# A change to a kernel

A Trainium2 kernel in raw Bass for eight cores. Each change is traced through the code before it is run; then its result is given, and at the end why.

## The reference

~~~python
import numpy as np
import jax
import jax.numpy as jnp
def _softmax(x, axis=-1):
    return jax.nn.softmax(x, axis=axis)
def _gelu(x):
    return jax.nn.gelu(x, approximate=True)
def _silu(x):
    return jax.nn.silu(x)
def _sigmoid(x):
    return jax.nn.sigmoid(x)
def _layernorm(x, axis=-1, eps=1e-5):
    m = jnp.mean(x, axis=axis, keepdims=True)
    v = jnp.var(x, axis=axis, keepdims=True)
    return (x - m) / jnp.sqrt(v + eps)
def _scatter_add(tgt, idx, src, axis=0):
    return tgt.at[idx].add(src)
def _segment_sum(src, seg, n):
    return jax.ops.segment_sum(src, seg, n)
kernel_name = 'mk_adj_resnorm_d1_adj_128_955b45'
def setup_inputs(seed: int = 0):
    np.random.seed(seed)
    _w = jnp.asarray
    def _rec_inputs():
        import jax
        import jax.numpy as jnp
        _gk = jax.random.key(seed)
        x = -0.000929 + 1 * jax.random.normal(jax.random.fold_in(_gk, 1), (8192, 128), jnp.float32)
        _w = (1.0 + jnp.arange(8192, dtype=jnp.float32)) ** -0.5
        _w = _w / _w.mean()
        _pij = jnp.clip(0.000976562 * _w[:, None] * _w[None, :], 0.0, 1.0)
        _a = jax.random.uniform(jax.random.fold_in(_gk, 2), (8192, 8192)) < _pij
        adj = _a.astype(jnp.int32)
        return x, adj
    x, adj = _rec_inputs()
    def _L0_gnn_setup():
        import jax, jax.numpy as jnp
        import numpy as np
        NEG_INF = -1000000000.0
        key = jax.random.key(seed)
        k1, k2, k3, k4 = jax.random.split(key, 4)
        N, Fin, Fout = (8192, 128, 128)
        h = jax.random.normal(k1, (N, Fin), dtype=jnp.float32)
        adj = jax.random.randint(k2, (N, N), 0, 2, dtype=jnp.int32)
        W = jax.random.normal(k3, (Fin, Fout), dtype=jnp.float32) * (1.0 / np.sqrt(Fin))
        a = jax.random.normal(k4, (2 * Fout,), dtype=jnp.float32) * (1.0 / np.sqrt(2 * Fout))
        return {'h': h, 'adj': adj, 'W': W, 'a': a}
    _L0_gnn_all = _L0_gnn_setup()
    _L0_gnn_in = {k: v for k, v in _L0_gnn_all.items() if k in ('W', 'a', )}
    del _L0_gnn_all
    return {
        "x": x,
        "adj": adj,
        "L0_gnn_W": _L0_gnn_in["W"],
        "L0_gnn_a": _L0_gnn_in["a"],
    }
def reference(x, adj, L0_gnn_W, L0_gnn_a):
    import jax
    import jax.numpy as jnp
    def _L0_gnn_ref(h, adj, W, a):
        import jax, jax.numpy as jnp
        import numpy as np
        NEG_INF = -1000000000.0
        Fout = W.shape[1]
        Wh = h @ W
        a1, a2 = (a[:Fout], a[Fout:])
        s_key = Wh @ a1
        s_qry = Wh @ a2
        e = jax.nn.leaky_relu(s_qry[:, None] + s_key[None, :], negative_slope=0.2)
        scores = jnp.where(adj > 0, e, jnp.float32(NEG_INF))
        attention = jax.nn.softmax(scores, axis=1)
        h_prime = attention @ Wh
        return jax.nn.elu(h_prime)
    x = _layernorm(x + _L0_gnn_ref(x, adj, L0_gnn_W, L0_gnn_a), axis=-1)
    return x
_drawn_inputs = setup_inputs
def setup_inputs(seed=0):
    import zlib
    import numpy as np
    out = dict(_drawn_inputs(seed))
    spreads = {}
    factors = {}
    for name, (base, spread) in spreads.items():
        noise = np.random.default_rng([zlib.crc32(name.encode()), seed]).standard_normal(out[name].shape)
        drawn = base * np.exp(spread * noise) if base else spread * noise
        out[name] = jnp.asarray(drawn.astype(out[name].dtype))
    for name, factor in factors.items():
        out[name] = (out[name] * factor).astype(out[name].dtype)
    return out
~~~

## The kernel

This version passes the check below.

~~~python
from contextlib import ExitStack
import concourse.bass as bass
from concourse import mybir
CORES = 8
P = 128
N = 8192
D = 128
E = D + 1
NQ = N // CORES
HQ = NQ // 2
T = NQ // P
NB = N // P
CHUNKS = [T, 8, 12, 12, 12, 12]
START = [sum(CHUNKS[:c]) for c in range(len(CHUNKS))]
END = [START[c] + CHUNKS[c] for c in range(len(CHUNKS))]
NC = len(CHUNKS)
BIG = max(CHUNKS[1:])
X_PIECES = [(0, 0, 4, -1), (0, 4, 8, -1), (1, 0, 4, 6), (1, 4, 8, 7)]
X_PIECES += [(2, 4 * k, 4 * k + 4, 9 + 2 * k) for k in range(3)]
X_PIECES += [(c, 4 * k, 4 * k + 4, START[c] - 10 + 2 * k) for c in range(3, NC) for k in range(3)]
X_FIRST = {START[c] + lo: k for k, (c, lo, hi, before) in enumerate(X_PIECES)}
X_COUNT = [sum(piece[0] <= c for piece in X_PIECES) for c in range(NC)]
DOT_SLOTS = 8
EXP_LAG = 1
MERGE_LAG = 6
ADJ_SLOTS = 12
MASK_SLOTS = 8
W_SLOTS = 14
HALVED = [0, 1, NB - 1]
TAIL = 8
UNITS = [(0, 3), (3, 5), (5, 7), (7, 8)]
NU = len(UNITS)
STORE_ORDER = [0, 1, 2, 3]
TRANSPOSE_LAG = 4
PROJECT_LAG = {3: 8, 2: 8, 1: 7}
WARM = (5, 3, 7)
SLOPE = 0.8
OPEN = 2.0 ** 96
FLOOR = -82.0
LIMIT = 2.0 ** 95
EPS = 1e-5
TINY = 2.0 ** -100
SCORE_AFTER = {5: [2, 3]}
SCORE_AFTER.update({X_PIECES[k][3]: [k] for k in range(X_COUNT[1], len(X_PIECES))})
ARGS_AFTER = {6: 1}
ARGS_AFTER.update({X_PIECES[X_COUNT[c] - 1][3] + 1: c for c in range(2, NC)})
MERGE_AFTER = {END[c] + MERGE_LAG - 1: c for c in range(1, NC - 1)}
def build(nc, x, xT, adjT, W, WTa, out):
    F32, BF16, I32 = mybir.dt.float32, mybir.dt.bfloat16, mybir.dt.int32
    ALU, ACT, AX = mybir.AluOpType, mybir.ActivationFunctionType, mybir.AxisListType
    ctx = ExitStack()
    with ctx:
        def sb(name, shape, dt=F32):
            return ctx.enter_context(nc.sbuf_tensor(name, shape, dt))
        def sem(name):
            return ctx.enter_context(nc.semaphore(name))
        ident = sb("ident", [P, P])
        ones = sb("ones", [P, P])
        over_n = sb("over_n", [P, P])
        minus_half = sb("minus_half", [P, 3])
        wa_t = sb("wa_t", [P, D + 2])
        w_in = sb("w_in", [P, D])
        k_key = sb("k_key", [P, D])
        k_qry = sb("k_qry", [P, P])
        s_t = sb("s_t", [P, T, P])
        xq_t = s_t[:, :, :].rearrange("p t q -> p (t q)")
        xs = [sb("x_own", [P, T, D])] + [sb(f"x_ring{i}", [P, BIG, D]) for i in range(2)]
        zs = [sb("z_own", [P, T, E])] + [sb(f"z_ring{i}", [P, BIG, E]) for i in range(2)]
        xk = [xs[0 if c == 0 else 1 + c % 2] for c in range(NC)]
        z = [zs[0 if c == 0 else 1 + c % 2] for c in range(NC)]
        dot = sb("dot", [P, DOT_SLOTS, D])
        sk = sb("sk", [P, NB])
        sk_max = sb("sk_max", [P, NC])
        kmax = sb("kmax", [P, NC])
        g_bias = sb("g_bias", [P, 1])
        b_arg = sb("b_arg", [P, NB])
        u_arg = sb("u_arg", [P, NB])
        f_arg = sb("f_arg", [P, NC])
        u = sb("u", [P, NB])
        f = sb("f", [P, NC])
        r = sb("r", [P, NQ])
        adj = sb("adj", [P, ADJ_SLOTS, NQ], I32)
        mask = sb("mask", [P, MASK_SLOTS, NQ], BF16)
        wts = sb("wts", [P, W_SLOTS, NQ])
        x_acc = sb("x_acc", [P, 4, D])
        x_sum = sb("x_sum", [P, D])
        x_mean = sb("x_mean", [P, E])
        x_less1 = sb("x_less1", [P, T, D])
        merged = sb("merged", [P, T, E])
        s = sb("s", [P, T, E])
        rden = sb("rden", [P, T])
        h_scaled = sb("h_scaled", [P, T, D])
        e = sb("exp_h", [P, T, D])
        o = e
        y = sb("y", [P, T, D])
        stats = sb("stats", [P, T, 6])
        mean_var = sb("mean_var", [P, T, 2])
        var_eps = sb("var_eps", [P, T])
        rstd = sb("rstd", [P, T])
        shift = sb("shift", [P, T])
        acc_a = ctx.enter_context(nc.psum_tensor("acc_a", [P, 4, 512], F32))
        acc_b = ctx.enter_context(nc.psum_tensor("acc_b", [P, 3, 512], F32))
        spare = ctx.enter_context(nc.psum_tensor("spare", [P, 512], F32))
        in_a = [(NC - 1 - c) % 2 == 0 for c in range(NC)]
        warm_ps = (acc_a if in_a[0] else acc_b)[:, 0, 0:P]
        k_qry_ps = (acc_a if in_a[0] else acc_b)[:, 2, 0:P]
        sq_ps = [(acc_a if in_a[1] else acc_b)[:, half, :] for half in range(2)]
        k_key_ps = spare[:, 0:D]
        x_mean_ps = spare[:, 0:D]
        st_ps = [acc_b[:, i, 0:3 * P].rearrange("p (t d) -> p t d", d=P) for i in range(2)]
        h_ps = [bank[:, 0:3 * D].rearrange("p (t d) -> p t d", d=D) for bank in (acc_b[:, 2, :], spare)]
        def place(c, t):
            if in_a[c]:
                return next((n, t - lo) for n, (lo, hi) in enumerate(UNITS) if lo <= t < hi)
            return t // 3, t % 3
        def acc(c, t):
            bank, k = place(c, t)
            return (acc_a if in_a[c] else acc_b)[:, bank, k * E:(k + 1) * E]
        def chunk_of(i):
            return next(c for c in range(NC) if i < END[c])
        def parts_of(c):
            flat = merged[:, :, :].rearrange("p t e -> p (t e)")
            six = flat[:, 0:6 * E].rearrange("p (k n) -> p k n", k=2)
            four = flat[:, 3 * E:7 * E].rearrange("p (k n) -> p k n", k=2)
            if in_a[c]:
                return [(flat[:, 0:3 * E], acc_a[:, 0, 0:3 * E]), (four, acc_a[:, 1:3, 0:2 * E]),
                        (flat[:, 7 * E:8 * E], acc_a[:, 3, 0:E])]
            return [(six, acc_b[:, 0:2, 0:3 * E]), (flat[:, 6 * E:8 * E], acc_b[:, 2, 0:2 * E])]
        s_wa = sem("wT_and_a_loaded")
        s_w = sem("w_loaded")
        s_xq = [sem(f"xT_half{half}_loaded") for half in range(2)]
        s_x = [sem(f"x_piece{k}_loaded") for k in range(len(X_PIECES))]
        s_adj = [sem(f"adj_loaded{i}") for i in range(ADJ_SLOTS)]
        s_ones = sem("ones_ready")
        s_const = sem("constants_ready")
        s_kk = sem("k_key_in_psum")
        s_kq = sem("k_qry_in_psum")
        s_kqc = sem("k_qry_copied")
        s_sq = sem("query_scores_in_psum")
        s_dots = sem("chunks_scored")
        s_sk = sem("key_blocks_scored")
        s_kmax = sem("kmax_ready")
        s_g = sem("g_bias_ready")
        s_arg = sem("exponents_ready")
        s_bu = sem("b_u_f_ready")
        s_re = sem("r_exponentials_ready")
        s_r = sem("r_ready")
        s_z = sem("pieces_of_z_ready")
        s_xa = sem("chunks_of_x_summed")
        s_mask_half = sem("first_halves_of_masks_ready")
        s_mask = sem("masks_ready")
        s_wts_half = sem("first_halves_of_weight_blocks_ready")
        s_wts = sem("weight_blocks_ready")
        s_used = sem("weight_blocks_used")
        s_merge = sem("chunks_merged")
        s_xs = sem("x_sum_ready")
        s_xl = sem("x_less1_ready")
        s_xm = sem("x_mean_in_psum")
        s_xt = sem("x_mean_ready")
        s_base = sem("earlier_sums_ready")
        s_acc = sem("units_summed")
        s_s = sem("units_of_sums_ready")
        s_stp = sem("transposed_sums_in_psum")
        s_st = sem("transposed_sums_copied")
        s_h = sem("h_in_psum")
        s_pos = sem("positive_parts_ready")
        s_rd = sem("rden_ready")
        s_hc = sem("h_scaled")
        s_exp = sem("exp_ready")
        s_y = sem("y_ready")
        s_stats = sem("statistics_ready")
        s_var = sem("variances_ready")
        s_rstd = sem("rstd_ready")
        s_shift = sem("shifts_of_large_units_ready")
        s_o = [sem(f"out_of_unit{n}_ready") for n in range(NU)]
        s_out = sem("out_stored")
        s_dve = sem("vector_steps")
        s_pool = sem("gpsimd_steps")
        block = ctx.enter_context(nc.Block())
        @block.sync
        def _(sp):
            sp.dma_start(wa_t[:, :], WTa).then_inc(s_wa, 16)
            def load_x(k):
                c, lo, hi, _ = X_PIECES[k]
                if c >= 3:
                    sp.wait_ge(s_dots, c - 1)
                    sp.wait_ge(s_z, X_COUNT[c - 2])
                    sp.wait_ge(s_xa, c - 1)
                rows = x[START[c] * P:END[c] * P, :].rearrange("(p b) d -> p b d", p=P)
                sp.dma_start(xk[c][:, lo:hi, :], rows[:, lo:hi, :]).then_inc(s_x[k], 16)
            load_x(0)
            load_x(1)
            for half in range(2):
                q = slice(half * HQ, half * HQ + HQ)
                sp.dma_start(xq_t[:, q], xT[:, q]).then_inc(s_xq[half], 16)
            for i in range(NB):
                for k, (_, _, _, before) in enumerate(X_PIECES):
                    if before == i:
                        load_x(k)
                if i == NB // 2:
                    sp.dma_start(w_in[:, :], W).then_inc(s_w, 16)
                if i == ADJ_SLOTS:
                    sp.wait_ge(s_wts, 1)
                if i >= ADJ_SLOTS:
                    sp.wait_ge(s_mask, i - ADJ_SLOTS + 1)
                sp.dma_start(adj[:, i % ADJ_SLOTS, :], adjT[i, :, :]).then_inc(s_adj[i % ADJ_SLOTS], 16)
            rows = out.rearrange("(p t) d -> p t d", t=T)
            for n, (lo, hi) in sorted(enumerate(UNITS), key=lambda unit: STORE_ORDER.index(unit[0])):
                sp.wait_ge(s_o[n], 1)
                sp.dma_start(rows[:, lo:hi, :], o[:, lo:hi, :]).then_inc(s_out, 16)
            sp.wait_ge(s_out, 16 * NU)
        @block.gpsimd
        def _(pool):
            steps = [0]
            def after(ins):
                steps[0] += 1
                ins.then_inc(s_pool, 1)
                pool.wait_ge(s_pool, steps[0])
            after(nc.gpsimd.memset(ident[:, :], 0.0))
            nc.gpsimd.affine_select(out=ident[:, :], in_=ident[:, :], compare_op=ALU.not_equal, fill=1.0, base=0,
                                    pattern=[[-1, P]], channel_multiplier=1).then_inc(s_const, 1)
            nc.gpsimd.memset(over_n[:, :], 1.0 / N)
            nc.gpsimd.memset(x_acc[:, :, :], 0.0)
            nc.gpsimd.memset(x_mean[:, D:E], TINY)
            nc.gpsimd.memset(minus_half[:, :], -0.5).then_inc(s_const, 1)
            pool.wait_ge(s_const, 2)
            def sum_x(c):
                for lo in range(0, CHUNKS[c], 4):
                    add = nc.gpsimd.tensor_tensor(x_acc[:, :, :], x_acc[:, :, :], xk[c][:, lo:lo + 4, :], ALU.add)
                    if lo + 4 < CHUNKS[c]:
                        after(add)
                add.then_inc(s_xa, 1)
                pool.wait_ge(s_xa, c + 1)
            for c in range(NC):
                pool.wait_ge(s_dots, c + 1)
                nc.gpsimd.partition_all_reduce(kmax[:, c:c + 1], sk_max[:, c:c + 1], P,
                                               bass.bass_isa.ReduceOp.max).then_inc(s_kmax, 1)
                pool.wait_ge(s_bu, c + 1)
                for k in range(X_COUNT[c - 1] if c else 0, X_COUNT[c]):
                    _, lo, hi, _ = X_PIECES[k]
                    pool.wait_ge(s_x[k], 16)
                    nc.gpsimd.tensor_tensor(z[c][:, lo:hi, 0:D], xk[c][:, lo:hi, :],
                                            z[c][:, lo:hi, D:E].to_broadcast([P, hi - lo, D]), ALU.mult).then_inc(s_z, 1)
                sum_x(c)
            after(nc.gpsimd.tensor_tensor(x_acc[:, 0:2, :], x_acc[:, 0:2, :], x_acc[:, 2:4, :], ALU.add))
            nc.gpsimd.tensor_tensor(x_sum[:, :], x_acc[:, 0, :], x_acc[:, 1, :], ALU.add).then_inc(s_xs, 1)
            nc.gpsimd.tensor_scalar(x_less1[:, :, :], xk[0][:, :, :], -1.0, None, ALU.add).then_inc(s_xl, 1)
            for n, (lo, hi) in enumerate(UNITS):
                pool.wait_ge(s_var, n + 1)
                nc.gpsimd.tensor_tensor(rstd[:, lo:hi], var_eps[:, lo:hi], minus_half[:, 0:hi - lo], ALU.pow)\
                    .then_inc(s_rstd, 1)
        @block.scalar
        def _(act):
            act.wait_ge(s_ones, 1)
            nc.scalar.activation(f[:, 0:1], ones[:, 0:1], ACT.Exp)
            act.wait_ge(s_kq, 1)
            nc.scalar.activation(k_qry[:, :], k_qry_ps, ACT.Copy).then_inc(s_kqc, 1)
            def masks(i, lo=0, hi=NQ):
                act.wait_ge(s_adj[i % ADJ_SLOTS], 16 * (i // ADJ_SLOTS) + 16)
                if i >= MASK_SLOTS:
                    act.wait_ge(s_wts, i - MASK_SLOTS + 1)
                return nc.scalar.activation(mask[:, i % MASK_SLOTS, lo:hi], adj[:, i % ADJ_SLOTS, lo:hi],
                                            ACT.Relu, scale=OPEN)
            def exponentials(c):
                n, cols = CHUNKS[c], slice(START[c], END[c])
                act.wait_ge(s_arg, c + 1)
                if c >= 3:
                    act.wait_ge(s_used, END[c - 2])
                nc.scalar.activation(u[:, cols], u_arg[:, cols], ACT.Exp, scale=-SLOPE)
                if c >= 1:
                    nc.scalar.activation(f[:, c:c + 1], f_arg[:, c:c + 1], ACT.Exp)
                nc.scalar.activation(z[c][:, 0:n, D], b_arg[:, cols], ACT.Exp).then_inc(s_bu, 1)
            for half in range(2):
                q = slice(half * HQ, half * HQ + HQ)
                act.wait_ge(s_sq, half + 1)
                act.wait_ge(s_g, 1)
                nc.scalar.activation(r[:, q], sq_ps[half], ACT.Exp, scale=SLOPE, bias=g_bias[:, :]).then_inc(s_re, 1)
                if half == 0:
                    exponentials(0)
                else:
                    masks(0, HQ, NQ).then_inc(s_mask, 1)
            for i in range(1, NB):
                if i in HALVED:
                    masks(i, 0, HQ).then_inc(s_mask_half, 1)
                    masks(i, HQ, NQ).then_inc(s_mask, 1)
                else:
                    masks(i).then_inc(s_mask, 1)
                if i - EXP_LAG in ARGS_AFTER:
                    exponentials(ARGS_AFTER[i - EXP_LAG])
                if i == END[0] + MERGE_LAG - 1:
                    act.wait_ge(s_used, END[0])
                    for m, sums in parts_of(0):
                        last = nc.scalar.activation(m, sums, ACT.Copy)
                    last.then_inc(s_merge, 1)
            def copy_transposed(n):
                lo, hi = UNITS[n]
                act.wait_ge(s_stp, n + 1)
                nc.scalar.activation(s_t[:, lo:hi, :], st_ps[n % 2][:, 0:hi - lo, :], ACT.Copy).then_inc(s_st, 1)
            def exp_h(n):
                lo, hi = UNITS[n]
                act.wait_ge(s_hc, n + 1)
                nc.scalar.activation(e[:, lo:hi, :], h_scaled[:, lo:hi, :], ACT.Exp).then_inc(s_exp, 1)
            def normalise_unit(n):
                lo, hi = UNITS[n]
                act.wait_ge(s_shift, n + 1)
                for t in range(lo, hi):
                    last = nc.scalar.activation(o[:, t, :], y[:, t, :], ACT.Identity, scale=rstd[:, t:t + 1],
                                                bias=shift[:, t:t + 1])
                last.then_inc(s_o[n], 1)
            copy_transposed(0)
            exp_h(0)
            copy_transposed(1)
            exp_h(1)
            normalise_unit(0)
            copy_transposed(2)
            copy_transposed(3)
            exp_h(2)
            exp_h(3)
            normalise_unit(1)
        @block.vector
        def _(dve):
            steps = [0]
            def after(ins):
                steps[0] += 1
                ins.then_inc(s_dve, 1)
                dve.wait_ge(s_dve, steps[0])
            nc.vector.memset(ones[:, :], 1.0).then_inc(s_ones, 1)
            dve.wait_ge(s_kk, 1)
            after(nc.vector.tensor_copy(k_key[:, :], k_key_ps))
            def score(k):
                c, lo, hi, _ = X_PIECES[k]
                dve.wait_ge(s_x[k], 16)
                for j in range(START[c] + lo, START[c] + hi):
                    if j >= DOT_SLOTS:
                        dve.wait_ge(s_sk, j - DOT_SLOTS + 1)
                    nc.vector.scalar_tensor_tensor(
                        out=dot[:, j % DOT_SLOTS, :], in0=xk[c][:, j - START[c], :], scalar=1.0, in1=k_key[:, :],
                        op0=ALU.mult, op1=ALU.mult, accum_out=sk[:, j:j + 1]).then_inc(s_sk, 1)
                if hi == CHUNKS[c]:
                    dve.wait_ge(s_sk, END[c])
                    nc.vector.reduce_max(sk_max[:, c:c + 1], sk[:, 0:END[c]], AX.X).then_inc(s_dots, 1)
            def exponents(c):
                cols = slice(START[c], END[c])
                dve.wait_ge(s_kmax, c + 1)
                if c == 0:
                    nc.vector.tensor_scalar(g_bias[:, :], kmax[:, 0:1], SLOPE, None, ALU.mult).then_inc(s_g, 1)
                else:
                    nc.vector.tensor_tensor(f_arg[:, c:c + 1], kmax[:, c - 1:c], kmax[:, c:c + 1], ALU.subtract)
                nc.vector.tensor_scalar(u_arg[:, cols], sk[:, cols], kmax[:, 0:1], FLOOR, ALU.subtract, ALU.max)
                nc.vector.tensor_scalar(b_arg[:, cols], sk[:, cols], kmax[:, c:c + 1], None, ALU.subtract)\
                    .then_inc(s_arg, 1)
            def weights(i, lo=0, hi=NQ):
                if i >= W_SLOTS and lo == 0:
                    dve.wait_ge(s_used, i - W_SLOTS + 1)
                return nc.vector.scalar_tensor_tensor(
                    out=wts[:, i % W_SLOTS, lo:hi], in0=r[:, lo:hi], scalar=u[:, i:i + 1],
                    in1=mask[:, i % MASK_SLOTS, lo:hi], op0=ALU.max, op1=ALU.min)
            def half_weights(i, half):
                if half == 1:
                    dve.wait_ge(s_mask, i + 1)
                elif i > 0:
                    dve.wait_ge(s_mask_half, HALVED.index(i))
                weights(i, half * HQ, half * HQ + HQ).then_inc((s_wts_half, s_wts)[half], 1)
            def merge(c):
                dve.wait_ge(s_used, END[c])
                dve.wait_ge(s_merge, c)
                for m, sums in parts_of(c):
                    last = nc.vector.scalar_tensor_tensor(out=m, in0=m, scalar=f[:, c:c + 1], in1=sums,
                                                          op0=ALU.mult, op1=ALU.add)
                last.then_inc(s_merge, 1)
            score(0)
            score(1)
            exponents(0)
            dve.wait_ge(s_adj[0], 16)
            after(nc.vector.tensor_scalar(mask[:, 0, 0:HQ], adj[:, 0, 0:HQ], OPEN, 0.0, ALU.mult, ALU.max))
            for half in range(2):
                q = slice(half * HQ, half * HQ + HQ)
                dve.wait_ge(s_re, half + 1)
                nc.vector.tensor_scalar(r[:, q], r[:, q], LIMIT, None, ALU.min).then_inc(s_r, 1)
                dve.wait_ge(s_r, half + 1)
                dve.wait_ge(s_bu, 1)
                half_weights(0, half)
            chunk = 0
            for i in range(NB):
                if chunk_of(i) != chunk:
                    chunk = chunk_of(i)
                    dve.wait_ge(s_bu, chunk + 1)
                if i in HALVED:
                    if i >= 1:
                        half_weights(i, 0)
                        half_weights(i, 1)
                else:
                    dve.wait_ge(s_mask, i + 1)
                    weights(i).then_inc(s_wts, 1)
                for k in SCORE_AFTER.get(i, []):
                    score(k)
                if i in ARGS_AFTER:
                    exponents(ARGS_AFTER[i])
                if i in MERGE_AFTER:
                    merge(MERGE_AFTER[i])
            dve.wait_ge(s_xm, 1)
            nc.vector.tensor_scalar(x_mean[:, 0:D], x_mean_ps, TINY, None, ALU.mult).then_inc(s_xt, 1)
            dve.wait_ge(s_xt, 1)
            dve.wait_ge(s_merge, NC - 1)
            nc.vector.scalar_tensor_tensor(out=merged[:, :, :], in0=merged[:, :, :], scalar=f[:, NC - 1:NC],
                                           in1=x_mean[:, :].unsqueeze(1).to_broadcast([P, T, E]),
                                           op0=ALU.mult, op1=ALU.add).then_inc(s_base, 1)
            dve.wait_ge(s_base, 1)
            def sums(n):
                lo, hi = UNITS[n]
                dve.wait_ge(s_acc, n + 1)
                nc.vector.tensor_tensor(s[:, lo:hi, :], merged[:, lo:hi, :],
                                        acc_a[:, n, 0:(hi - lo) * E].rearrange("p (t e) -> p t e", e=E), ALU.add)\
                    .then_inc(s_s, 1)
                dve.wait_ge(s_s, n + 1)
                nc.vector.reciprocal(rden[:, lo:hi], s[:, lo:hi, D]).then_inc(s_rd, 1)
            def scale_h(n):
                lo, hi = UNITS[n]
                dve.wait_ge(s_h, n + 1)
                dve.wait_ge(s_rd, n + 1)
                h = h_ps[n % 2][:, 0:hi - lo, :]
                if hi - lo == 1:
                    last = nc.vector.tensor_scalar(h_scaled[:, lo, :], h[:, 0, :], rden[:, lo:hi], None, ALU.mult)
                else:
                    last = nc.vector.tensor_tensor(h_scaled[:, lo:hi, :], h,
                                                   rden[:, lo:hi].unsqueeze(2).to_broadcast([P, hi - lo, D]), ALU.mult)
                last.then_inc(s_hc, 1)
            def positive(n):
                lo, hi = UNITS[n]
                dve.wait_ge(s_hc, n + 1)
                dve.wait_ge(s_xl, 1)
                nc.vector.scalar_tensor_tensor(out=y[:, lo:hi, :], in0=h_scaled[:, lo:hi, :], scalar=0.0,
                                               in1=x_less1[:, lo:hi, :], op0=ALU.max, op1=ALU.add).then_inc(s_pos, 1)
            def residual(n):
                lo, hi = UNITS[n]
                dve.wait_ge(s_pos, n + 1)
                dve.wait_ge(s_exp, n + 1)
                nc.vector.scalar_tensor_tensor(out=y[:, lo:hi, :], in0=e[:, lo:hi, :], scalar=1.0,
                                               in1=y[:, lo:hi, :], op0=ALU.min, op1=ALU.add).then_inc(s_y, 1)
            def statistics(n):
                lo, hi = UNITS[n]
                dve.wait_ge(s_y, n + 1)
                for t in range(lo, hi):
                    last = nc.vector.bn_stats(stats[:, t, :], y[:, t, :])
                last.then_inc(s_stats, 1)
            def variance(n):
                lo, hi = UNITS[n]
                dve.wait_ge(s_stats, n + 1)
                for t in range(lo, hi):
                    last = nc.vector.bn_aggr(mean_var[:, t, :], stats[:, t, :])
                after(last)
                nc.vector.tensor_scalar(var_eps[:, lo:hi], mean_var[:, lo:hi, 1], EPS, None, ALU.add).then_inc(s_var, 1)
            def shift_unit(n):
                lo, hi = UNITS[n]
                dve.wait_ge(s_rstd, n + 1)
                nc.vector.scalar_tensor_tensor(out=shift[:, lo:hi], in0=mean_var[:, lo:hi, 0], scalar=-1.0,
                                               in1=rstd[:, lo:hi], op0=ALU.mult, op1=ALU.mult).then_inc(s_shift, 1)
            def normalise(n):
                lo, hi = UNITS[n]
                dve.wait_ge(s_rstd, n + 1)
                for t in range(lo, hi):
                    last = nc.vector.tensor_scalar(o[:, t, :], y[:, t, :], mean_var[:, t, 0:1], rstd[:, t:t + 1],
                                                   ALU.subtract, ALU.mult)
                last.then_inc(s_o[n], 1)
            sums(0)
            scale_h(0)
            positive(0)
            residual(0)
            sums(1)
            statistics(0)
            variance(0)
            scale_h(1)
            positive(1)
            shift_unit(0)
            residual(1)
            statistics(1)
            sums(2)
            variance(1)
            sums(3)
            scale_h(2)
            positive(2)
            shift_unit(1)
            scale_h(3)
            residual(2)
            positive(3)
            residual(3)
            statistics(2)
            statistics(3)
            variance(2)
            variance(3)
            normalise(2)
            normalise(3)
        @block.tensor
        def _(pe):
            def keep_warm(n):
                for _ in range(n):
                    nc.tensor.matmul(warm_ps, ones[:, :], ones[:, :], start=True, stop=True)
            pe.wait_ge(s_ones, 1)
            keep_warm(WARM[0])
            w_t = wa_t[:, 0:D]
            pe.wait_ge(s_wa, 16)
            nc.tensor.matmul(k_key_ps, wa_t[:, D:D + 1].to_broadcast([P, P]), w_t, start=True, stop=True)\
                .then_inc(s_kk, 1)
            nc.tensor.matmul(k_qry_ps, w_t, wa_t[:, D + 1:D + 2].to_broadcast([P, P]), start=True, stop=True)\
                .then_inc(s_kq, 1)
            keep_warm(WARM[1])
            pe.wait_ge(s_kqc, 1)
            for half in range(2):
                pe.wait_ge(s_xq[half], 16)
                nc.tensor.matmul(sq_ps[half], k_qry[:, :], xq_t[:, half * HQ:half * HQ + HQ],
                                 start=True, stop=True).then_inc(s_sq, 1)
            keep_warm(WARM[2])
            def product(c, i, t):
                return nc.tensor.matmul(acc(c, t), wts[:, i % W_SLOTS, t * P:(t + 1) * P], z[c][:, i - START[c], :],
                                        start=i == START[c] and place(c, t)[1] == 0, stop=i == END[c] - 1,
                                        skip_group_check=True)
            def wait_for_weights(i, t):
                if i in HALVED and t == 0:
                    pe.wait_ge(s_wts_half, HALVED.index(i) + 1)
                elif t == (T // 2 if i in HALVED else 0):
                    pe.wait_ge(s_wts, i + 1)
            def wait_for_z(i):
                if i in X_FIRST:
                    pe.wait_ge(s_z, X_FIRST[i] + 1)
            for i in range(NB - TAIL):
                c = chunk_of(i)
                wait_for_z(i)
                if i == START[c]:
                    if c >= 2:
                        pe.wait_ge(s_merge, c - 1)
                    if c == 1:
                        pe.wait_ge(s_re, 2)
                for t in range(T):
                    wait_for_weights(i, t)
                    last = product(c, i, t)
                last.then_inc(s_used, 1)
            pe.wait_ge(s_xs, 1)
            nc.tensor.matmul(x_mean_ps, over_n[:, :], x_sum[:, :], start=True, stop=True).then_inc(s_xm, 1)
            def transposes(n):
                lo, hi = UNITS[n]
                pe.wait_ge(s_s, n + 1)
                if n == 0:
                    pe.wait_ge(s_merge, NC - 1)
                if n >= 2:
                    pe.wait_ge(s_st, n - 1)
                for t in range(lo, hi):
                    last = nc.tensor.transpose(st_ps[n % 2][:, t - lo, :], s[:, t, 0:D], ident[:, :])
                last.then_inc(s_stp, 1)
            def project(n):
                lo, hi = UNITS[n]
                pe.wait_ge(s_st, n + 1)
                pe.wait_ge(s_w, 16)
                if n >= 2:
                    pe.wait_ge(s_hc, n - 1)
                for t in range(lo, hi):
                    last = nc.tensor.matmul(h_ps[n % 2][:, t - lo, :], s_t[:, t, :], w_in[:, :],
                                            start=True, stop=True)
                last.then_inc(s_h, 1)
            at = {}
            for n, (lo, hi) in enumerate(UNITS):
                at.setdefault(min(hi * TAIL + TRANSPOSE_LAG, T * TAIL) - 1, []).append((transposes, n))
                at.setdefault(min(hi * TAIL + PROJECT_LAG[hi - lo], T * TAIL) - 1, []).append((project, n))
            for k in range(T * TAIL):
                t, i = k // TAIL, NB - TAIL + k % TAIL
                if t == 0:
                    wait_for_z(i)
                wait_for_weights(i, t)
                last = product(NC - 1, i, t)
                if i == NB - 1 and t + 1 in [hi for _, hi in UNITS]:
                    last.then_inc(s_acc, 1)
                for step, n in at.get(k, []):
                    step(n)
def kernel(x, adj, L0_gnn_W, L0_gnn_a):
    import numpy as np
    import concourse.bacc as bacc
    from concourse.bass_utils import run_bass_kernel_spmd
    x, adj, W, a = (np.asarray(v) for v in (x, adj, L0_gnn_W, L0_gnn_a))
    def key_order(core):
        return (np.arange(N) + core * NQ) % N
    def blocks(adj_own, order):
        by_query = adj_own.reshape(P, T, N).transpose(1, 0, 2).reshape(NQ, N)
        by_key = by_query.T[order]
        parts = [by_key[START[c] * P:END[c] * P].reshape(P, CHUNKS[c], NQ).transpose(1, 0, 2) for c in range(NC)]
        return np.ascontiguousarray(np.concatenate(parts))
    maps = []
    for core in range(CORES):
        own = slice(core * NQ, (core + 1) * NQ)
        order = key_order(core)
        maps.append({
            "x": np.ascontiguousarray(x[order]),
            "xT": np.ascontiguousarray(x[own].reshape(P, T, D).transpose(2, 1, 0).reshape(D, NQ)),
            "adjT": blocks(adj[own], order),
            "W": np.ascontiguousarray(W),
            "WTa": np.ascontiguousarray(np.concatenate([W.T, a.reshape(2, D).T], axis=1)),
        })
    nc = bacc.Bacc("TRN2", target_bir_lowering=False, num_devices=1)
    args = [nc.dram_tensor(k, v.shape, mybir.dt.from_np(v.dtype), kind="ExternalInput").ap()
            for k, v in maps[0].items()]
    out = nc.dram_tensor("out", (NQ, D), mybir.dt.float32, kind="ExternalOutput").ap()
    build(nc, *args, out)
    results = run_bass_kernel_spmd(nc, maps, core_ids=list(range(CORES))).results
    return np.concatenate([results[core]["out"] for core in range(CORES)])
~~~

## The check

Each version is built for the chip and then run in the instruction-level simulator with its race detector on. The run must end, and the outputs must be finite and agree with the reference within bounds. A version can fail by a data race, a semaphore race, a deadlock, NaN or inf, wrong values, a read of memory that it has not written, or a refusal by the build. The simulator fills memory that was never written with NaN and refuses most reads of bytes that still belong to an earlier tile. The race detector takes semaphore waits and drains, with what follows from them, as order. Queue order serves between TensorE's matmuls and transposes, except in the row-tile case below; on another engine it does not order a compute instruction's write after an earlier compute instruction's read, whatever the distance. It also counts as data races, when nothing orders them, two engines on one PSUM bank and 32-partition quadrant, reads included; two matmuls from different row tiles of one tiling mode into one bank and quadrant; and two Pool instructions in which different Q7 cores both read or both write the same 16 partitions, the cores being counted from each operand's start partition. A wait on an engine's compute instruction covers its earlier compute instructions. Most reads of SBUF or PSUM bytes last written under another tensor's name are refused, padding included.

## Change 1, to the kernel above

~~~diff
--- before.py
+++ after.py
@@ -10,18 +10,16 @@
 HQ = NQ // 2
 T = NQ // P
 NB = N // P
-CHUNKS = [T, 8, 12, 12, 12, 12]
+CHUNKS = [T, 8, 12, 16, 20]
 START = [sum(CHUNKS[:c]) for c in range(len(CHUNKS))]
 END = [START[c] + CHUNKS[c] for c in range(len(CHUNKS))]
 NC = len(CHUNKS)
-BIG = max(CHUNKS[1:])
-X_PIECES = [(0, 0, 4, -1), (0, 4, 8, -1), (1, 0, 4, 6), (1, 4, 8, 7)]
-X_PIECES += [(2, 4 * k, 4 * k + 4, 9 + 2 * k) for k in range(3)]
-X_PIECES += [(c, 4 * k, 4 * k + 4, START[c] - 10 + 2 * k) for c in range(3, NC) for k in range(3)]
-X_FIRST = {START[c] + lo: k for k, (c, lo, hi, before) in enumerate(X_PIECES)}
+X_PIECES = [(0, 0, 4, -1), (0, 4, 8, -1), (1, 0, 4, 1), (1, 4, 8, 2)]
+X_PIECES += [(2, 4 * k, 4 * k + 4, 5 + k) for k in range(3)]
+X_PIECES += [(3, 4 * k, 4 * k + 4, 11 + 2 * k) for k in range(4)]
+X_PIECES += [(4, 4 * k, 4 * k + 4, 24 + 2 * k) for k in range(5)]
 X_COUNT = [sum(piece[0] <= c for piece in X_PIECES) for c in range(NC)]
 DOT_SLOTS = 8
-EXP_LAG = 1
 MERGE_LAG = 6
 ADJ_SLOTS = 12
 MASK_SLOTS = 8
@@ -40,11 +38,15 @@
 LIMIT = 2.0 ** 95
 EPS = 1e-5
 TINY = 2.0 ** -100
-SCORE_AFTER = {5: [2, 3]}
-SCORE_AFTER.update({X_PIECES[k][3]: [k] for k in range(X_COUNT[1], len(X_PIECES))})
-ARGS_AFTER = {6: 1}
-ARGS_AFTER.update({X_PIECES[X_COUNT[c] - 1][3] + 1: c for c in range(2, NC)})
+SCORE_AFTER = {1: [2], 2: [3], 7: [4], 8: [5], 9: [6], 13: [7], 15: [8], 17: [9], 19: [10],
+               26: [11], 28: [12], 30: [13], 32: [14], 34: [15]}
+ARGS_AFTER = {5: 1, 13: 2, 25: 3, 41: 4}
+SUM_AFTER = {43: 0, 45: 1, 47: 2, 51: 3, 54: 4}
+X_SUM_AFTER = 55
 MERGE_AFTER = {END[c] + MERGE_LAG - 1: c for c in range(1, NC - 1)}
+SPREAD_AFTER = {3: 1, 10: 2, 20: 3, 35: 4}
+EXP_AFTER = {START[c] - 1: c for c in range(1, NC)}
+X_LESS1_AFTER = 58
 def build(nc, x, xT, adjT, W, WTa, out):
     F32, BF16, I32 = mybir.dt.float32, mybir.dt.bfloat16, mybir.dt.int32
     ALU, ACT, AX = mybir.AluOpType, mybir.ActivationFunctionType, mybir.AxisListType
@@ -64,10 +66,8 @@
         k_qry = sb("k_qry", [P, P])
         s_t = sb("s_t", [P, T, P])
         xq_t = s_t[:, :, :].rearrange("p t q -> p (t q)")
-        xs = [sb("x_own", [P, T, D])] + [sb(f"x_ring{i}", [P, BIG, D]) for i in range(2)]
-        zs = [sb("z_own", [P, T, E])] + [sb(f"z_ring{i}", [P, BIG, E]) for i in range(2)]
-        xk = [xs[0 if c == 0 else 1 + c % 2] for c in range(NC)]
-        z = [zs[0 if c == 0 else 1 + c % 2] for c in range(NC)]
+        x_all = sb("x_all", [P, NB, D])
+        z_all = sb("z_all", [P, NB, E])
         dot = sb("dot", [P, DOT_SLOTS, D])
         sk = sb("sk", [P, NB])
         sk_max = sb("sk_max", [P, NC])
@@ -82,17 +82,17 @@
         adj = sb("adj", [P, ADJ_SLOTS, NQ], I32)
         mask = sb("mask", [P, MASK_SLOTS, NQ], BF16)
         wts = sb("wts", [P, W_SLOTS, NQ])
-        x_acc = sb("x_acc", [P, 4, D])
+        x_part = sb("x_part", [P, NC, D])
         x_sum = sb("x_sum", [P, D])
         x_mean = sb("x_mean", [P, E])
-        x_less1 = sb("x_less1", [P, T, D])
-        merged = sb("merged", [P, T, E])
-        s = sb("s", [P, T, E])
+        merged = z_all[:, 0:T, :]
+        s = z_all[:, T:2 * T, :]
+        x_less1 = x_all[:, 0:T, :]
+        y = x_all[:, T:2 * T, :]
+        e = x_all[:, 2 * T:3 * T, :]
+        h_scaled = x_all[:, 3 * T:4 * T, :]
         rden = sb("rden", [P, T])
-        h_scaled = sb("h_scaled", [P, T, D])
-        e = sb("exp_h", [P, T, D])
         o = e
-        y = sb("y", [P, T, D])
         stats = sb("stats", [P, T, 6])
         mean_var = sb("mean_var", [P, T, 2])
         var_eps = sb("var_eps", [P, T])
@@ -107,6 +107,7 @@
         sq_ps = [(acc_a if in_a[1] else acc_b)[:, half, :] for half in range(2)]
         k_key_ps = spare[:, 0:D]
         x_mean_ps = spare[:, 0:D]
+        spread_ps = spare[:, P:2 * P]
         st_ps = [acc_b[:, i, 0:3 * P].rearrange("p (t d) -> p t d", d=P) for i in range(2)]
         h_ps = [bank[:, 0:3 * D].rearrange("p (t d) -> p t d", d=D) for bank in (acc_b[:, 2, :], spare)]
         def place(c, t):
@@ -119,7 +120,7 @@
         def chunk_of(i):
             return next(c for c in range(NC) if i < END[c])
         def parts_of(c):
-            flat = merged[:, :, :].rearrange("p t e -> p (t e)")
+            flat = merged.rearrange("p t e -> p (t e)")
             six = flat[:, 0:6 * E].rearrange("p (k n) -> p k n", k=2)
             four = flat[:, 3 * E:7 * E].rearrange("p (k n) -> p k n", k=2)
             if in_a[c]:
@@ -138,14 +139,14 @@
         s_kqc = sem("k_qry_copied")
         s_sq = sem("query_scores_in_psum")
         s_dots = sem("chunks_scored")
+        s_spread = sem("greatest_scores_in_psum")
         s_sk = sem("key_blocks_scored")
-        s_kmax = sem("kmax_ready")
         s_g = sem("g_bias_ready")
         s_arg = sem("exponents_ready")
         s_bu = sem("b_u_f_ready")
         s_re = sem("r_exponentials_ready")
         s_r = sem("r_ready")
-        s_z = sem("pieces_of_z_ready")
+        s_z = sem("blocks_of_z_ready")
         s_xa = sem("chunks_of_x_summed")
         s_mask_half = sem("first_halves_of_masks_ready")
         s_mask = sem("masks_ready")
@@ -182,12 +183,8 @@
             sp.dma_start(wa_t[:, :], WTa).then_inc(s_wa, 16)
             def load_x(k):
                 c, lo, hi, _ = X_PIECES[k]
-                if c >= 3:
-                    sp.wait_ge(s_dots, c - 1)
-                    sp.wait_ge(s_z, X_COUNT[c - 2])
-                    sp.wait_ge(s_xa, c - 1)
                 rows = x[START[c] * P:END[c] * P, :].rearrange("(p b) d -> p b d", p=P)
-                sp.dma_start(xk[c][:, lo:hi, :], rows[:, lo:hi, :]).then_inc(s_x[k], 16)
+                sp.dma_start(x_all[:, START[c] + lo:START[c] + hi, :], rows[:, lo:hi, :]).then_inc(s_x[k], 16)
             load_x(0)
             load_x(1)
             for half in range(2):
@@ -220,31 +217,9 @@
             nc.gpsimd.affine_select(out=ident[:, :], in_=ident[:, :], compare_op=ALU.not_equal, fill=1.0, base=0,
                                     pattern=[[-1, P]], channel_multiplier=1).then_inc(s_const, 1)
             nc.gpsimd.memset(over_n[:, :], 1.0 / N)
-            nc.gpsimd.memset(x_acc[:, :, :], 0.0)
             nc.gpsimd.memset(x_mean[:, D:E], TINY)
             nc.gpsimd.memset(minus_half[:, :], -0.5).then_inc(s_const, 1)
             pool.wait_ge(s_const, 2)
-            def sum_x(c):
-                for lo in range(0, CHUNKS[c], 4):
-                    add = nc.gpsimd.tensor_tensor(x_acc[:, :, :], x_acc[:, :, :], xk[c][:, lo:lo + 4, :], ALU.add)
-                    if lo + 4 < CHUNKS[c]:
-                        after(add)
-                add.then_inc(s_xa, 1)
-                pool.wait_ge(s_xa, c + 1)
-            for c in range(NC):
-                pool.wait_ge(s_dots, c + 1)
-                nc.gpsimd.partition_all_reduce(kmax[:, c:c + 1], sk_max[:, c:c + 1], P,
-                                               bass.bass_isa.ReduceOp.max).then_inc(s_kmax, 1)
-                pool.wait_ge(s_bu, c + 1)
-                for k in range(X_COUNT[c - 1] if c else 0, X_COUNT[c]):
-                    _, lo, hi, _ = X_PIECES[k]
-                    pool.wait_ge(s_x[k], 16)
-                    nc.gpsimd.tensor_tensor(z[c][:, lo:hi, 0:D], xk[c][:, lo:hi, :],
-                                            z[c][:, lo:hi, D:E].to_broadcast([P, hi - lo, D]), ALU.mult).then_inc(s_z, 1)
-                sum_x(c)
-            after(nc.gpsimd.tensor_tensor(x_acc[:, 0:2, :], x_acc[:, 0:2, :], x_acc[:, 2:4, :], ALU.add))
-            nc.gpsimd.tensor_tensor(x_sum[:, :], x_acc[:, 0, :], x_acc[:, 1, :], ALU.add).then_inc(s_xs, 1)
-            nc.gpsimd.tensor_scalar(x_less1[:, :, :], xk[0][:, :, :], -1.0, None, ALU.add).then_inc(s_xl, 1)
             for n, (lo, hi) in enumerate(UNITS):
                 pool.wait_ge(s_var, n + 1)
                 nc.gpsimd.tensor_tensor(rstd[:, lo:hi], var_eps[:, lo:hi], minus_half[:, 0:hi - lo], ALU.pow)\
@@ -264,12 +239,18 @@
             def exponentials(c):
                 n, cols = CHUNKS[c], slice(START[c], END[c])
                 act.wait_ge(s_arg, c + 1)
-                if c >= 3:
-                    act.wait_ge(s_used, END[c - 2])
                 nc.scalar.activation(u[:, cols], u_arg[:, cols], ACT.Exp, scale=-SLOPE)
                 if c >= 1:
                     nc.scalar.activation(f[:, c:c + 1], f_arg[:, c:c + 1], ACT.Exp)
-                nc.scalar.activation(z[c][:, 0:n, D], b_arg[:, cols], ACT.Exp).then_inc(s_bu, 1)
+                nc.scalar.activation(z_all[:, cols, D], b_arg[:, cols], ACT.Exp).then_inc(s_bu, 1)
+            def scaled_x(i):
+                c = chunk_of(i)
+                act.wait_ge(s_bu, c + 1)
+                for k, (of, lo, hi, _) in enumerate(X_PIECES):
+                    if i == START[of] + lo:
+                        act.wait_ge(s_x[k], 16)
+                nc.scalar.activation(z_all[:, i, 0:D], x_all[:, i, :], ACT.Copy, scale=z_all[:, i, D:E])\
+                    .then_inc(s_z, 1)
             for half in range(2):
                 q = slice(half * HQ, half * HQ + HQ)
                 act.wait_ge(s_sq, half + 1)
@@ -277,6 +258,7 @@
                 nc.scalar.activation(r[:, q], sq_ps[half], ACT.Exp, scale=SLOPE, bias=g_bias[:, :]).then_inc(s_re, 1)
                 if half == 0:
                     exponentials(0)
+                    scaled_x(0)
                 else:
                     masks(0, HQ, NQ).then_inc(s_mask, 1)
             for i in range(1, NB):
@@ -285,13 +267,18 @@
                     masks(i, HQ, NQ).then_inc(s_mask, 1)
                 else:
                     masks(i).then_inc(s_mask, 1)
-                if i - EXP_LAG in ARGS_AFTER:
-                    exponentials(ARGS_AFTER[i - EXP_LAG])
+                scaled_x(i)
+                if i in EXP_AFTER:
+                    exponentials(EXP_AFTER[i])
                 if i == END[0] + MERGE_LAG - 1:
                     act.wait_ge(s_used, END[0])
                     for m, sums in parts_of(0):
                         last = nc.scalar.activation(m, sums, ACT.Copy)
                     last.then_inc(s_merge, 1)
+                if i == X_LESS1_AFTER:
+                    act.wait_ge(s_xa, 1)
+                    act.wait_ge(s_z, T)
+                    nc.scalar.activation(x_less1, x_less1, ACT.Copy, bias=-1.0).then_inc(s_xl, 1)
             def copy_transposed(n):
                 lo, hi = UNITS[n]
                 act.wait_ge(s_stp, n + 1)
@@ -334,14 +321,15 @@
                     if j >= DOT_SLOTS:
                         dve.wait_ge(s_sk, j - DOT_SLOTS + 1)
                     nc.vector.scalar_tensor_tensor(
-                        out=dot[:, j % DOT_SLOTS, :], in0=xk[c][:, j - START[c], :], scalar=1.0, in1=k_key[:, :],
+                        out=dot[:, j % DOT_SLOTS, :], in0=x_all[:, j, :], scalar=1.0, in1=k_key[:, :],
                         op0=ALU.mult, op1=ALU.mult, accum_out=sk[:, j:j + 1]).then_inc(s_sk, 1)
                 if hi == CHUNKS[c]:
                     dve.wait_ge(s_sk, END[c])
                     nc.vector.reduce_max(sk_max[:, c:c + 1], sk[:, 0:END[c]], AX.X).then_inc(s_dots, 1)
             def exponents(c):
                 cols = slice(START[c], END[c])
-                dve.wait_ge(s_kmax, c + 1)
+                dve.wait_ge(s_spread, c + 1)
+                after(nc.vector.reduce_max(kmax[:, c:c + 1], spread_ps, AX.X))
                 if c == 0:
                     nc.vector.tensor_scalar(g_bias[:, :], kmax[:, 0:1], SLOPE, None, ALU.mult).then_inc(s_g, 1)
                 else:
@@ -368,6 +356,9 @@
                     last = nc.vector.scalar_tensor_tensor(out=m, in0=m, scalar=f[:, c:c + 1], in1=sums,
                                                           op0=ALU.mult, op1=ALU.add)
                 last.then_inc(s_merge, 1)
+            def sum_x(c):
+                nc.vector.tensor_reduce(x_part[:, c, :], x_all[:, START[c]:END[c], :].rearrange("p b d -> p d b"),
+                                        AX.X, ALU.add).then_inc(s_xa, 1)
             score(0)
             score(1)
             exponents(0)
@@ -398,11 +389,18 @@
                     exponents(ARGS_AFTER[i])
                 if i in MERGE_AFTER:
                     merge(MERGE_AFTER[i])
+                if i in SUM_AFTER:
+                    sum_x(SUM_AFTER[i])
+                if i == X_SUM_AFTER:
+                    dve.wait_ge(s_xa, NC)
+                    nc.vector.tensor_reduce(x_sum[:, :], x_part[:, :, :].rearrange("p c d -> p d c"),
+                                            AX.X, ALU.add).then_inc(s_xs, 1)
             dve.wait_ge(s_xm, 1)
+            dve.wait_ge(s_const, 2)
             nc.vector.tensor_scalar(x_mean[:, 0:D], x_mean_ps, TINY, None, ALU.mult).then_inc(s_xt, 1)
             dve.wait_ge(s_xt, 1)
             dve.wait_ge(s_merge, NC - 1)
-            nc.vector.scalar_tensor_tensor(out=merged[:, :, :], in0=merged[:, :, :], scalar=f[:, NC - 1:NC],
+            nc.vector.scalar_tensor_tensor(out=merged, in0=merged, scalar=f[:, NC - 1:NC],
                                            in1=x_mean[:, :].unsqueeze(1).to_broadcast([P, T, E]),
                                            op0=ALU.mult, op1=ALU.add).then_inc(s_base, 1)
             dve.wait_ge(s_base, 1)
@@ -509,9 +507,8 @@
                 pe.wait_ge(s_xq[half], 16)
                 nc.tensor.matmul(sq_ps[half], k_qry[:, :], xq_t[:, half * HQ:half * HQ + HQ],
                                  start=True, stop=True).then_inc(s_sq, 1)
-            keep_warm(WARM[2])
             def product(c, i, t):
-                return nc.tensor.matmul(acc(c, t), wts[:, i % W_SLOTS, t * P:(t + 1) * P], z[c][:, i - START[c], :],
+                return nc.tensor.matmul(acc(c, t), wts[:, i % W_SLOTS, t * P:(t + 1) * P], z_all[:, i, :],
                                         start=i == START[c] and place(c, t)[1] == 0, stop=i == END[c] - 1,
                                         skip_group_check=True)
             def wait_for_weights(i, t):
@@ -519,12 +516,17 @@
                     pe.wait_ge(s_wts_half, HALVED.index(i) + 1)
                 elif t == (T // 2 if i in HALVED else 0):
                     pe.wait_ge(s_wts, i + 1)
-            def wait_for_z(i):
-                if i in X_FIRST:
-                    pe.wait_ge(s_z, X_FIRST[i] + 1)
+            def spread(c):
+                pe.wait_ge(s_dots, c + 1)
+                if c == 0:
+                    pe.wait_ge(s_const, 1)
+                nc.tensor.matmul(spread_ps, sk_max[:, c:c + 1].to_broadcast([P, P]), ident[:, :],
+                                 start=True, stop=True).then_inc(s_spread, 1)
+            spread(0)
+            keep_warm(WARM[2])
             for i in range(NB - TAIL):
                 c = chunk_of(i)
-                wait_for_z(i)
+                pe.wait_ge(s_z, i + 1)
                 if i == START[c]:
                     if c >= 2:
                         pe.wait_ge(s_merge, c - 1)
@@ -534,7 +536,10 @@
                     wait_for_weights(i, t)
                     last = product(c, i, t)
                 last.then_inc(s_used, 1)
+                if i in SPREAD_AFTER:
+                    spread(SPREAD_AFTER[i])
             pe.wait_ge(s_xs, 1)
+            pe.wait_ge(s_const, 2)
             nc.tensor.matmul(x_mean_ps, over_n[:, :], x_sum[:, :], start=True, stop=True).then_inc(s_xm, 1)
             def transposes(n):
                 lo, hi = UNITS[n]
@@ -563,7 +568,7 @@
             for k in range(T * TAIL):
                 t, i = k // TAIL, NB - TAIL + k % TAIL
                 if t == 0:
-                    wait_for_z(i)
+                    pe.wait_ge(s_z, i + 1)
                 wait_for_weights(i, t)
                 last = product(NC - 1, i, t)
                 if i == NB - 1 and t + 1 in [hi for _, hi in UNITS]:
~~~

### Trace

1. Hunks in order.
- Constants: CHUNKS becomes [8,8,12,16,20], NC=5, START=[0,8,16,28,44], END=[8,16,28,44,64]. There are 16 x pieces, and new tables SCORE/ARGS/SUM/SPREAD/EXP_AFTER.
- Buffers: x_all and z_all replace the rings. merged and s become slices of z_all; x_less1, y, e and h_scaled become slices of x_all. x_part replaces x_acc.
- PSUM: spread_ps = spare[:,128:256].
- Semaphores: s_kmax goes, s_spread comes, s_z counts blocks.
- SP: load_x loses its three waits.
- Pool: loses sums, z products, max and x_less1.
- ACT: gains scaled_x, exponentials by EXP_AFTER, and x_less1 at i=58.
- DVE: reduce_max of spread_ps, sum_x, x_sum.
- PE: spread(c), per-block s_z waits, keep_warm(WARM[2]) moved, s_const waits.

2. Space, in bytes per partition. ident, ones, over_n, minus_half: 1548. wa_t, w_in, k_key, k_qry: 2056, running 3604. s_t 4096: 7700. x_all 32768 and z_all 33024: 73492. dot 4096: 77588. sk, sk_max, kmax, g_bias, b_arg, u_arg, f_arg, u, f: 1108, giving 78696. r 4096, adj 49152, mask 16384, wts 57344: 205672. x_part 2560, x_sum 512, x_mean 516: 209260. rden, stats, mean_var and the three small ones: 384, giving 209644. The SBUF page leaves about 208 KiB = 212992 after the descriptor scratch. About 3,200 remain; rounding the small tensors up to 32 bytes costs under 200. It fits, narrowly.

3. Parity of the accumulators. in_a[c] = (4-c)%2==0 gives True, False, True, False, True. So warm_ps is acc_a bank 0, k_qry_ps acc_a bank 2, sq_ps acc_b banks 0 and 1. Does chunk 0 collide in acc_a with the k_qry copy? PE holds `pe.wait_ge(s_kqc, 1)` first; the warm matmuls before that use bank 0, not 2. Chunk 1 writes acc_b only after `pe.wait_ge(s_re, 2)`, when ACT has read sq_ps.

4. The bank `spare`. k_key_ps is read by DVE under `after`, before score(0), so s_dots>=1 covers it for spread(0). spread(c+1) waits s_dots c+2. Does that cover DVE's read of spread c? exponents(0) precedes the loop, and s_dots 2 comes at i=2. exponents(1) is at i=5, s_dots 3 at 9. exponents(2) is at 13 while s_dots 4 is at 19; exponents(3) at 25 and s_dots 5 at 34. Each read also ends in `after`. The x_mean matmul waits s_xs from i=55, past exponents(4) at 41. Every reuse is ordered.

5. Value of spread. The stationary operand is sk_max[:,c] broadcast over M, the moving one ident: out[m,n]=sk_max[n]. The maximum over n is the global maximum, equal on all partitions. ident comes from Pool; `pe.wait_ge(s_const, 1)` follows the affine_select. over_n and x_mean's last column get s_const 2 from PE and DVE. fp32 output of 128 columns lies in one bank.

6. Waits between engines. At the start: PE does sq, then spread(0) on s_dots 1; DVE needs only s_x and s_kk for that, then s_spread 1, then s_g lets ACT start r. ACT scaled_x(0) waits its own s_bu 1. No cycle.
- First trip: DVE i=5 waits s_spread 2, sent after PE block 3. That needs wts 4 (done) and z 4, from ACT i=3, which waits on no later DVE step. ACT i=7 waits s_arg 2 from DVE i=5, whose masks are issued.
- DVE i=13 waits spread 2, after PE block 10: z 11 needs s_bu 2 from ACT i=7, and block 8 needs only s_re. ACT i=13 waits s_used 8.
- Middle: DVE i=25 waits spread 3 after block 20. Block 16 needs s_merge 1 from ACT i=13; z 21 needs s_bu 3 from ACT i=15, fed by DVE 13.
- ACT 27 waits DVE 25; DVE 28 waits s_bu 4. PE 28 waits s_merge 2 from DVE 21.
- Last: DVE 41 waits spread 4 after block 35, with s_dots 5 from DVE 34. ACT 43 waits DVE 41; PE 44 waits s_merge 3 from DVE 33; merge(3) at 49 needs s_used 44.
ACT's mask lead of 8 and the 14 weight slots never bind against these. Progress holds throughout.

7. Loads. Piece 15 has before=32, and SP by then has waited s_mask 20 for i=31; score(15) is at i=34. Pieces 2 and 3 load before adj 1 and 2. Every piece is loaded before its score. The three removed waits guarded a ring that no longer exists; x_all has one DMA per byte.

8. merged over z_all[:,0:8]. ACT writes it at i=13 after s_used 8. PE's uses followed s_z 8, so PE reads and ACT's earlier writes are both behind the wait. s over blocks 8..15: sums waits s_acc, from PE after every s_z. s_merge reaches 1+3=4=NC-1. The part shapes are unchanged and blocks are contiguous rows of E.

9. The x_all aliases, where queue order does not help a write after a read.
- x_less1, blocks 0..7: ACT waits s_xa 1 (DVE's scores and sum_x(0), i=43) and s_z 8 (its own reads).
- y, blocks 8..15: DVE has waited s_xa 5 for its sums; s_xl covers ACT's scaled_x up to 58.
- e, blocks 16..23: ACT's wait on s_hc covers DVE's s_xa wait; its own scaled_x reads are covered through s_stp, since PE had waited s_z 64.
- h_scaled, blocks 24..31: DVE waits s_h from PE, after s_z 64, and s_xa 5.
All names stay x_all, so no foreign bytes are read.

10. scaled_x operands. `scale=z_all[:, i, D:E]` is [P,1] fp32, written by exponentials(c); `act.wait_ge(s_bu, c + 1)` orders it. The s_x wait falls on the first block of each piece, and later blocks follow on the same queue. PE's s_z i+1 covers column D too. The ScalarE page allows a scale as immediate or per-partition pointer and an immediate bias; Copy gets special operand handling that the Trainium skill does not detail, so `ACT.Copy, bias=-1.0` keeps a little doubt.

11. Sums. sum_x views [P,D,b] and reduces the innermost axis to [P,D] in fp32; DVE has waited every s_x by score. x_sum waits s_xa 5 before reading x_part. `tensor_reduce(out, in, AX.X, ALU.add)` has an argument order that the printed lines do not confirm; reduce_max has the same leading order. f[:,c] for merges is covered by s_bu at chunk changes (merge(1) at i=21 after s_bu 3).

12. Weighing. No fault was found. The riskiest access is the write of e over x_all blocks 16..23 by the engine that read them, closed by `act.wait_ge(s_stp, n + 1)` through PE's s_z waits. Residual doubts are the narrow space and the builder's handling of Copy with a bias. The forecast is that the version passes.

Verdict before the run: it passes the check (chance of passing: 83 in 100).

### Result

The version passed the check. It also gave the right result on a Trainium2 chip.

## Why change 1 passed

A near version failed with a data race:

~~~text
RaceCondition: Single-core race (core 0)
READ(over_n) without proper synchronization with prior op WRITE(over_n) which is Pool instruction #8, but this READ is only synchronized with Pool instructions through #7.
Prior Instruction I-205 :  PL Memset out=[dt.float32@over_n_set:[[128, 128], [1, 128]]] mode=Const constant=956301312 
Current Instruction I-1704 :  PE Matmult wait:S[x_sum_ready]>=1 out=[dt.float32@spare_set:[[512, 128], [1, 128]]] in=[dt.float32@x_sum_set:[[128, 128], [1, 128]], dt.float32@over_n_set:[[128, 128], [1, 128]]] start_tensor_calc=True stop_tensor_calc=True tile_size=(128, 128) tile_position=(0, 0)  update:S[x_mean_in_psum]++1
~~~

From that version to this one:

~~~diff
--- before.py
+++ after.py
@@ -44,5 +44,4 @@
 SUM_AFTER = {43: 0, 45: 1, 47: 2, 51: 3, 54: 4}
 X_SUM_AFTER = 55
-X_MEAN_BEFORE = 55
 MERGE_AFTER = {END[c] + MERGE_LAG - 1: c for c in range(1, NC - 1)}
 SPREAD_AFTER = {3: 1, 10: 2, 20: 3, 35: 4}
@@ -221,4 +220,5 @@
             nc.gpsimd.memset(x_mean[:, D:E], TINY)
             nc.gpsimd.memset(minus_half[:, :], -0.5).then_inc(s_const, 1)
+            pool.wait_ge(s_const, 2)
             for n, (lo, hi) in enumerate(UNITS):
                 pool.wait_ge(s_var, n + 1)
@@ -397,4 +397,5 @@
                                             AX.X, ALU.add).then_inc(s_xs, 1)
             dve.wait_ge(s_xm, 1)
+            dve.wait_ge(s_const, 2)
             nc.vector.tensor_scalar(x_mean[:, 0:D], x_mean_ps, TINY, None, ALU.mult).then_inc(s_xt, 1)
             dve.wait_ge(s_xt, 1)
@@ -532,7 +533,4 @@
                     if c == 1:
                         pe.wait_ge(s_re, 2)
-                if i == X_MEAN_BEFORE:
-                    pe.wait_ge(s_xs, 1)
-                    nc.tensor.matmul(x_mean_ps, over_n[:, :], x_sum[:, :], start=True, stop=True).then_inc(s_xm, 1)
                 for t in range(T):
                     wait_for_weights(i, t)
@@ -541,4 +539,7 @@
                 if i in SPREAD_AFTER:
                     spread(SPREAD_AFTER[i])
+            pe.wait_ge(s_xs, 1)
+            pe.wait_ge(s_const, 2)
+            nc.tensor.matmul(x_mean_ps, over_n[:, :], x_sum[:, :], start=True, stop=True).then_inc(s_xm, 1)
             def transposes(n):
                 lo, hi = UNITS[n]
~~~

The version holds because the `x_mean_ps` matmul waits for the right producers. It reads `over_n`, which Pool fills with a memset, and `x_sum`, which the vector engine now sums.

In the passing kernel before the change, `s_xs` was incremented by a Pool instruction later than that memset. `pe.wait_ge(s_xs, 1)` therefore covered `over_n` too, since a wait on an engine's compute instruction covers its earlier compute instructions. The change moves that increment to `dve`, moves `s_z` from Pool to ACT and drops Pool's `s_kmax`, so the cover is lost. Of Pool's counts `spread(0)` waits only for `s_const` 1, which sits on the `affine_select` before the memset. The added `pe.wait_ge(s_const, 2)` closes this: count 2 comes on the `minus_half` memset, after `over_n`.

The near version lacks that line. Its matmul under `if i == X_MEAN_BEFORE` waits for `s_xs` alone. The message names exactly this: I-1704 carries `wait:S[x_sum_ready]>=1`, and its read is "only synchronized with Pool instructions through #7", while I-205 is #8. The constant 956301312 is the bit pattern of 1/8192, the value of `1.0 / N`.

The rule is in the check and the message, and the Trainium skill's overview agrees: engines run in parallel and meet only through semaphores. The missing wait decides it, not the place of the matmul: between the two places PE waits for nothing that follows Pool's memset, except the added `s_const` 2. The diff's other two added waits, on `pool` and `dve`, concern `minus_half` and the last column of `x_mean`, which the message does not name.

The trace in hindsight. The forecast was right. 

Step 5 decided it: "over_n and x_mean's last column get s_const 2 from PE and DVE". It closed the risk that the near version failed on, though without saying that `s_xs` used to carry this cover from Pool. Step 12 ranked the write of `e` as riskiest instead; its closing chain through `s_stp` and the `s_z` waits recounts correctly.

The space total of 209644 bytes recounts. The result settles the doubts of steps 2, 10 and 11: the narrow space, `ACT.Copy` with `bias=-1.0`, and the argument order of `tensor_reduce`. The last two rested on builder behaviour that the printed lines do not show.

To carry over. When a change moves the producer behind a semaphore to another engine, list every buffer that the old engine's earlier instructions had made safe for the waiter. Check that each, constants such as `over_n` included, is still covered by a wait now.
